# Reordering of the interleaved `MIX` schedule (relative-position fills, FFN, next layer's projections and maxima), with an added activation-table preload

A Trainium2 kernel in raw Bass, reviewed for correctness before it was run.

## The reference

~~~python
import numpy as np
import jax
import jax.numpy as jnp
def _softmax(x, axis=-1):
    return jax.nn.softmax(x, axis=axis)
def _gelu(x):
    return jax.nn.gelu(x, approximate=True)
def _silu(x):
    return jax.nn.silu(x)
def _sigmoid(x):
    return jax.nn.sigmoid(x)
def _layernorm(x, axis=-1, eps=1e-05):
    m = jnp.mean(x, axis=axis, keepdims=True)
    v = jnp.var(x, axis=axis, keepdims=True)
    return (x - m) / jnp.sqrt(v + eps)
def _scatter_add(tgt, idx, src, axis=0):
    return tgt.at[idx].add(src)
def _segment_sum(src, seg, n):
    return jax.ops.segment_sum(src, seg, n)
kernel_name = 'mk_conv_attn_hybrid_d2_conv_nhwc384_r4_0fae6f'
def setup_inputs(seed: int=0):
    np.random.seed(seed)
    _w = jnp.asarray
    def _rec_inputs():
        import jax
        import jax.numpy as jnp
        _gk = jax.random.key(seed)
        x = -0.0005963 + 1.001 * jax.random.normal(jax.random.fold_in(_gk, 1), (8, 32, 32, 96), jnp.float32)
        return x
    x = _rec_inputs()
    def _L0_conv_setup():
        import jax, jax.numpy as jnp
        import numpy as np
        B, H, W, C = (8, 32, 32, 96)
        NH, HD = (6, 16)
        SCALE = HD ** (-0.5)
        def _get_rel_pos(rel_pos, q_size, k_size):
            coords = jnp.arange(q_size)[:, None] - jnp.arange(k_size)[None, :] + (k_size - 1)
            return rel_pos[coords]
        key = jax.random.key(seed)
        ks = jax.random.split(key, 7)
        return {'x': jax.random.normal(ks[0], (B, H, W, C), jnp.float32), 'qkv_w': jax.random.normal(ks[1], (C, 3 * C), jnp.float32) * 0.02, 'qkv_b': jax.random.normal(ks[2], (3 * C,), jnp.float32) * 0.02, 'proj_w': jax.random.normal(ks[3], (C, C), jnp.float32) * 0.02, 'proj_b': jax.random.normal(ks[4], (C,), jnp.float32) * 0.02, 'rel_pos_h': jax.random.normal(ks[5], (2 * H - 1, HD), jnp.float32) * 0.02, 'rel_pos_w': jax.random.normal(ks[6], (2 * W - 1, HD), jnp.float32) * 0.02}
    _L0_conv_all = _L0_conv_setup()
    _L0_conv_in = {k: v for k, v in _L0_conv_all.items() if k in ('qkv_w', 'qkv_b', 'proj_w', 'proj_b', 'rel_pos_h', 'rel_pos_w')}
    del _L0_conv_all
    def _L1_attn_setup():
        import jax, jax.numpy as jnp
        import numpy as np
        import math
        B, T, N_EMBD, N_HEAD = (4, 1024, 96, 6)
        HEAD_DIM = N_EMBD // N_HEAD
        key = jax.random.key(seed)
        k1, k2, k3 = jax.random.split(key, 3)
        x = jax.random.normal(k1, (B, T, N_EMBD), dtype=jnp.float32)
        w_attn = jax.random.normal(k2, (N_EMBD, 3 * N_EMBD), dtype=jnp.float32) * 0.02
        w_proj = jax.random.normal(k3, (N_EMBD, N_EMBD), dtype=jnp.float32) * 0.02
        return {'x': x, 'w_attn': w_attn, 'w_proj': w_proj}
    _L1_attn_all = _L1_attn_setup()
    _L1_attn_in = {k: v for k, v in _L1_attn_all.items() if k in ('w_attn', 'w_proj')}
    del _L1_attn_all
    def _L1_ffn_setup():
        import jax, jax.numpy as jnp
        import numpy as np
        NUM_EXPERTS = 4
        TOP_K = 2
        DIM = 96
        HID = 4 * DIM
        key = jax.random.key(seed)
        ks = jax.random.split(key, 5)
        B, S = (16, 512)
        scale_in = 1.0 / np.sqrt(DIM)
        scale_hid = 1.0 / np.sqrt(HID)
        return {'x': jax.random.normal(ks[0], (B, S, DIM), dtype=jnp.float32), 'gate_w': jax.random.normal(ks[1], (DIM, NUM_EXPERTS), dtype=jnp.float32) * scale_in, 'gate_b': jnp.zeros((NUM_EXPERTS,), dtype=jnp.float32), 'w1': jax.random.normal(ks[2], (NUM_EXPERTS, DIM, HID), dtype=jnp.float32) * scale_in, 'b1': jnp.zeros((NUM_EXPERTS, HID), dtype=jnp.float32), 'w2': jax.random.normal(ks[3], (NUM_EXPERTS, HID, DIM), dtype=jnp.float32) * scale_hid, 'b2': jnp.zeros((NUM_EXPERTS, DIM), dtype=jnp.float32)}
    _L1_ffn_all = _L1_ffn_setup()
    _L1_ffn_in = {k: v for k, v in _L1_ffn_all.items() if k in ('gate_w', 'gate_b', 'w1', 'b1', 'w2', 'b2')}
    del _L1_ffn_all
    return {'x': x, 'L0_conv_qkv_w': _L0_conv_in['qkv_w'], 'L0_conv_qkv_b': _L0_conv_in['qkv_b'], 'L0_conv_proj_w': _L0_conv_in['proj_w'], 'L0_conv_proj_b': _L0_conv_in['proj_b'], 'L0_conv_rel_pos_h': _L0_conv_in['rel_pos_h'], 'L0_conv_rel_pos_w': _L0_conv_in['rel_pos_w'], 'L1_attn_w_attn': _L1_attn_in['w_attn'], 'L1_attn_w_proj': _L1_attn_in['w_proj'], 'L1_ffn_gate_w': _L1_ffn_in['gate_w'], 'L1_ffn_gate_b': _L1_ffn_in['gate_b'], 'L1_ffn_w1': _L1_ffn_in['w1'], 'L1_ffn_b1': _L1_ffn_in['b1'], 'L1_ffn_w2': _L1_ffn_in['w2'], 'L1_ffn_b2': _L1_ffn_in['b2']}
def reference(x, L0_conv_qkv_w, L0_conv_qkv_b, L0_conv_proj_w, L0_conv_proj_b, L0_conv_rel_pos_h, L0_conv_rel_pos_w, L1_attn_w_attn, L1_attn_w_proj, L1_ffn_gate_w, L1_ffn_gate_b, L1_ffn_w1, L1_ffn_b1, L1_ffn_w2, L1_ffn_b2):
    import jax
    import jax.numpy as jnp
    def _L0_conv_ref(x, qkv_w, qkv_b, proj_w, proj_b, rel_pos_h, rel_pos_w):
        import jax, jax.numpy as jnp
        import numpy as np
        B, H, W, C = (8, 32, 32, 96)
        NH, HD = (6, 16)
        SCALE = HD ** (-0.5)
        def _get_rel_pos(rel_pos, q_size, k_size):
            coords = jnp.arange(q_size)[:, None] - jnp.arange(k_size)[None, :] + (k_size - 1)
            return rel_pos[coords]
        b, h, w, c = x.shape
        hw = h * w
        qkv = x.reshape(b, hw, c) @ qkv_w + qkv_b
        qkv = qkv.reshape(b, hw, 3, NH, HD).transpose(2, 0, 3, 1, 4)
        qkv = qkv.reshape(3, b * NH, hw, HD)
        q, k, v = (qkv[0], qkv[1], qkv[2])
        attn = jnp.einsum('bqd,bkd->bqk', q * SCALE, k)
        Rh = _get_rel_pos(rel_pos_h, h, h)
        Rw = _get_rel_pos(rel_pos_w, w, w)
        r_q = q.reshape(b * NH, h, w, HD)
        rel_h = jnp.einsum('bhwc,hkc->bhwk', r_q, Rh)
        rel_w = jnp.einsum('bhwc,wkc->bhwk', r_q, Rw)
        attn = attn.reshape(b * NH, h, w, h, w) + rel_h[:, :, :, :, None] + rel_w[:, :, :, None, :]
        attn = attn.reshape(b * NH, hw, hw)
        attn = jax.nn.softmax(attn, axis=-1)
        out = jnp.einsum('bqk,bkd->bqd', attn, v)
        out = out.reshape(b, NH, h, w, HD).transpose(0, 2, 3, 1, 4).reshape(b, h, w, c)
        return out @ proj_w + proj_b
    def _L1_attn_ref(x, w_attn, w_proj):
        import jax, jax.numpy as jnp
        import numpy as np
        import math
        B, T, N_EMBD, N_HEAD = (4, 1024, 96, 6)
        HEAD_DIM = N_EMBD // N_HEAD
        b, t, c = x.shape
        qkv = x @ w_attn
        q, k, v = jnp.split(qkv, 3, axis=-1)
        q = q.reshape(b, t, N_HEAD, HEAD_DIM)
        k = k.reshape(b, t, N_HEAD, HEAD_DIM)
        v = v.reshape(b, t, N_HEAD, HEAD_DIM)
        scale = 1.0 / math.sqrt(HEAD_DIM)
        att = jnp.einsum('bqhd,bkhd->bhqk', q, k) * scale
        causal = jnp.tril(jnp.ones((t, t), dtype=bool))
        att = jnp.where(causal[None, None], att, jnp.finfo(att.dtype).min)
        att = jax.nn.softmax(att, axis=-1)
        out = jnp.einsum('bhqk,bkhd->bqhd', att, v).reshape(b, t, c)
        return out @ w_proj
    def _L1_ffn_ref(x, gate_w, gate_b, w1, b1, w2, b2):
        import jax, jax.numpy as jnp
        import numpy as np
        NUM_EXPERTS = 4
        TOP_K = 2
        DIM = 96
        HID = 4 * DIM
        scores = jnp.einsum('bsd,de->bse', x, gate_w) + gate_b
        probs = jax.nn.softmax(scores, axis=-1)
        topk_vals, topk_idx = jax.lax.top_k(probs, TOP_K)
        mask = jnp.sum(jax.nn.one_hot(topk_idx, NUM_EXPERTS, dtype=probs.dtype), axis=-2)
        masked = probs * mask
        masked = masked / (jnp.sum(masked, axis=-1, keepdims=True) + 1e-09)
        h = jax.nn.gelu(jnp.einsum('bsd,edh->ebsh', x, w1) + b1[:, None, None, :], approximate=False)
        y = jnp.einsum('ebsh,ehd->ebsd', h, w2) + b2[:, None, None, :]
        out = jnp.einsum('bse,ebsd->bsd', masked, y)
        return out
    def _gn(v, G=32, eps=1e-05):
        B_, H_, W_, C_ = v.shape
        g = v.reshape(B_, H_, W_, G, C_ // G)
        m = jnp.mean(g, axis=(1, 2, 4), keepdims=True)
        s = jnp.var(g, axis=(1, 2, 4), keepdims=True)
        return ((g - m) / jnp.sqrt(s + eps)).reshape(v.shape)
    def _ln_c(v, eps=1e-06):
        m = jnp.mean(v, axis=-1, keepdims=True)
        s = jnp.var(v, axis=-1, keepdims=True)
        return (v - m) / jnp.sqrt(s + eps)
    def _ln_t(v, eps=1e-05):
        m = jnp.mean(v, axis=-1, keepdims=True)
        s = jnp.var(v, axis=-1, keepdims=True)
        return (v - m) / jnp.sqrt(s + eps)
    def _to_tokens(v):
        B_, H_, W_, C_ = v.shape
        return v.reshape(B_, H_ * W_, C_)
    def _from_tokens(t, like):
        return t.reshape(like.shape)
    x = x + _L0_conv_ref(_gn(x), L0_conv_qkv_w, L0_conv_qkv_b, L0_conv_proj_w, L0_conv_proj_b, L0_conv_rel_pos_h, L0_conv_rel_pos_w)
    t = _to_tokens(x)
    t = t + _L1_attn_ref(_ln_t(t), L1_attn_w_attn, L1_attn_w_proj)
    t = t + _L1_ffn_ref(_ln_t(t), L1_ffn_gate_w, L1_ffn_gate_b, L1_ffn_w1, L1_ffn_b1, L1_ffn_w2, L1_ffn_b2)
    x = _from_tokens(t, x)
    return x
_drawn_inputs = setup_inputs
def setup_inputs(seed=0):
    import zlib
    import numpy as np
    out = dict(_drawn_inputs(seed))
    spreads = {'L1_ffn_gate_b': (0.0, 0.1), 'L1_ffn_b1': (0.0, 0.1), 'L1_ffn_b2': (0.0, 0.1)}
    factors = {'L0_conv_qkv_w': 6.966,
     'L0_conv_qkv_b': 3.371,
     'L0_conv_proj_w': 5.133,
     'L0_conv_rel_pos_h': 8.0,
     'L0_conv_rel_pos_w': 8.0,
     'L1_attn_w_attn': 4.666,
     'L1_attn_w_proj': 4.416}
    for name, (base, spread) in spreads.items():
        noise = np.random.default_rng([zlib.crc32(name.encode()), seed]).standard_normal(out[name].shape)
        drawn = base * np.exp(spread * noise) if base else spread * noise
        out[name] = jnp.asarray(drawn.astype(out[name].dtype))
    for name, factor in factors.items():
        out[name] = (out[name] * factor).astype(out[name].dtype)
    return out
~~~

## The kernel before

This version passed the check below.

Parts that the change does not touch are left out, as marked.

~~~python
from contextlib import ExitStack
import concourse.bass as bass
from concourse import mybir
F32 = mybir.dt.float32
F32R = mybir.dt.float32r
BF16 = mybir.dt.bfloat16
ALU = mybir.AluOpType
ACT = mybir.ActivationFunctionType
AX = mybir.AxisListType.X
B, HS, WS, C = 8, 32, 32, 96
T = HS * WS
NH, HD = 6, 16
P = 128
NT = T // P
HALF = 512
NC = T // HALF
PAIRS = NH // 2
NE, HID = 4, 384
HJ = HID // P
GROUP = C // 32
SCALE = HD ** -0.5
BIG = 1.0e30
WIN = 2 * HS - 1
GN_EPS, LN_EPS, GATE_EPS = 1e-5, 1e-5, 1e-9
REL_STEP = 4
REL_FILLS = HS // REL_STEP
ATT_FILLS = NH * NT
Q_SLOTS = (0, 0, 1, 1, 0, 2)
K_SLOTS = (0, 1, 0, 1, 2, 0)
C_ID, C_GRP, C_TIE, C_S1, C_S2, C_END = 0, 128, 224, 240, 241, 242
STAGES = ("p_gn", "p_qkv0", "gn", "attn1", "p_rel", "lead", "turn", "attn0", "qkv0", "attn0b", "norm", "mix")
LEAD = 8
def max_cols(layer, t, kc):
    return max(0, min(HALF, (t + 1) * P - kc * HALF)) if layer else HALF
def max_steps(layer, heads):
    return [(h, t, kc) for h in heads for t in range(NT) for kc in range(NC) if max_cols(layer, t, kc)]
MAX_STEPS = {"attn0": max_steps(0, range(2, NH)), "attn1": max_steps(1, range(2, NH)), "lead": max_steps(0, range(2))}
PER_PAIR = [len(MAX_STEPS[s]) // (PAIRS - 1) for s in ("attn0", "attn1")]
LEAD_EARLY = 8
MAXES = [("max", i) for i in range(2 * NT)]
MIX = ([("val0", 0), ("val0", 1)] + [("rel", g) for g in range(6)]
       + [("ln", 0), ("gate", 0), ("up", 0), ("up", 1), ("den", 0), ("down", 0), ("up", 2), ("rel", 6), ("down", 1), ("res", 0),
          ("up", 3), ("down", 2), ("rel", 7), ("up", 4), ("down", 3), ("nrm", 0), ("back", 0), ("up", 5), ("down", 4),
          ("up", 6), ("tr", 0), ("down", 5), ("up", 7), ("qk", 0), ("qk", 1), ("down", 6), ("val", 0), ("lev", 0), ("val", 1),
          ("back", 1), ("up", 8), ("down", 7), ("up", 9), ("down", 8), ("up", 10), ("back", 2), ("down", 9)]
       + MAXES[:2] + [("up", 11)] + MAXES[2:4] + [("down", 10)] + MAXES[4:6] + [("down", 11)] + MAXES[6:8] + [("back", 3)]
       + MAXES[8:])
def there(stage, kind):
    if stage in ("p_gn", "p_qkv0", "p_rel"):
        return kind == "first"
    if stage in ("gn", "qkv0", "rel"):
        return kind in ("first", "second", "body")
    if stage in ("attn1", "turn", "norm", "a"):
        return kind != "first"
    return kind != "last"
def parts(kind):
    return [p for p in ("rel", "a", "next_mix") if there(p, kind)]
def part_of(what):
    return "a" if what[0] in ("up", "down", "back", "gate") else "rel" if what[0] in ("rel", "val0") else "next_mix"
def steps(stage, kind):
    return [x for x in MIX if part_of(x) in parts(kind)]
def fills(stage, kind):
    return [x for x in steps(stage, kind) if x[0] in ("up", "rel", "max", "res", "tr", "qk", "val", "val0")]
def by_act(what):
    return what[0] in ("up", "tr", "val", "val0")
_ATT = {"attn0": 1, "attn1": 1}
_PROJ = {"norm": 1, "next_mix": 1}
_DEN = {"turn": 1, "next_mix": 1}
_GN = {"p_gn": 1, "gn": 1}
_QKV0 = {"p_qkv0": 1, "qkv0": 1}
_LEVELS = {"p_qkv0": 2, "qkv0": 2, "next_mix": 2}
_NORMS = {**_GN, **_PROJ}
INCS = {
    "xt_in": {"gn": 16}, "x0_in": {"attn0": 16}, "out_done": {"a": 16},
    "gstat": _GN, "xnt_gn": _GN,
    "var_ready": _NORMS, "ln_var": _NORMS, "rs0": _NORMS,
    "t_full": {"p_qkv0": 4, "attn1": ATT_FILLS, "p_rel": REL_FILLS, "attn0": 2 * NT, "qkv0": 2,
               "attn0b": ATT_FILLS - 2 * NT, "rel": REL_FILLS + 2, "a": NE * HJ, "next_mix": 6 + 2 * NT},
    "s_full": {**{s: len(m) for s, m in MAX_STEPS.items()}, "norm": 4, "a": 2 * NE},
    "m_full": {"attn1": PAIRS, "lead": 1, "attn0": PAIRS - 1, "a": 1},
    "gsum_full": _GN, "gsum_free": _GN,
    "y_full": {"a": NE},
    "o_free": {s: PAIRS for s in _ATT},
    "lvl1": _LEVELS, "lvl2": _LEVELS, "lvl3": {"p_qkv0": 2, "qkv0": 2, "next_mix": 1},
    "lvl3_k1": {"next_mix": 1}, "wide3": {"p_qkv0": 2, "qkv0": 2},
    "spill_q": {"p_qkv0": 32, "qkv0": 32, "next_mix": 16}, "spill_k": {"p_qkv0": 32, "qkv0": 32, "next_mix": 16},
    "qr_in": {"p_qkv0": 96, "qkv0": 96}, "ab_in": {"p_qkv0": 384, "qkv0": 384},
    "l1_in": {"next_mix": 192}, "l1_first": {"next_mix": 192},
    "rel_lead": {"p_rel": 2 * REL_FILLS, "rel": 2 * REL_FILLS},
    "rowmax": {"attn1": PAIRS - 1, "lead": 1, "attn0": PAIRS - 1},
    "negmax_in": {"attn1": 16 * PAIRS, "lead": 16, "attn0": 16 * (PAIRS - 1)},
    "p_used": {s: ATT_FILLS for s in _ATT},
    "h_used": {"a": NE * (HJ - 1)},
    "au_in": {s: 128 * PAIRS for s in _ATT},
    "lnl": _DEN, "il0": _DEN, "att_ready": _DEN, "xn_tok_ready": _PROJ,
    "gate_max_ready": {"a": 1}, "gate_exp_ready": {"a": 1},
    "pool_chain": {"turn": 4},
    "dve_chain": {"p_gn": 8, "gn": 8, "norm": 8, "a": 12, "next_mix": 10},
}
for _r in "tsmy":
    INCS[f"{_r}_free"] = dict(INCS[f"{_r}_full"])
INCS["ta_free"] = {"p_qkv0": 2, "rel": 2, "a": NE * HJ, "next_mix": 3}
INCS["t_free"] |= {"p_qkv0": 2, "rel": REL_FILLS, "a": 0, "next_mix": 3 + 2 * NT}
START = 2
def kind_of(it):
    if it is None:
        return "first"
    return "body" if not isinstance(it, int) else {0: "second", B - 2: "pre"}.get(it, "last")
def incs(sem, stage, kind):
    table = INCS[sem]
    if stage == "mix":
        return sum(table.get(p, 0) for p in parts(kind))
    return table.get(stage, 0) if there(stage, kind) else 0
def before(sem, stage, kind):
    return sum(incs(sem, s, kind) for s in STAGES[:STAGES.index(stage)])
def total(sem, kind):
    return before(sem, "mix", kind) + incs(sem, "mix", kind)
PER = {s: total(s, "body") for s in INCS}
def upto(sem, it, stage, n):
    kind = kind_of(it)
    here = START + before(sem, stage, kind) + n
    if it is None:
        return here
    here += total(sem, "first")
    if kind == "second":
        return here
    if kind == "last":
        return here + total(sem, "second") + (B - 3) * PER[sem] + total(sem, "pre")
    return it * PER[sem] + (total(sem, "second") - PER[sem] + here)
def att_t(layer, n):
    return ("attn0b", n - 2 * NT) if layer == 0 and n >= 2 * NT else (f"attn{layer}", n)
def att_m(layer, p):
    return ("attn1", p) if layer else ("attn0", p - 1) if p else ("lead", 0)
def next_layer0(it):
    return kind_of(it) in ("first", "second", "body")
def next_lead(it):
    return kind_of(it) != "last"
def t_slot(stage, n):
    return n % 2
def s_bank(stage, n):
    return n % 2
def q_from(layer, kt):
    return kt * P if layer else 0
def build(nc, x_tok, x_t, consts, hots, masks, w_qkv0, b_qkv0, w_p0, b_p0, rel_h, rel_w, w_qkv1, w_p1, gate_w, gate_b,
          w1, b1, w2, b2, out):
    with ExitStack() as ctx:
        def sb(name, shape, dt=F32):
            return ctx.enter_context(nc.sbuf_tensor(name, shape, dt))
        def ps(name, shape):
            return ctx.enter_context(nc.psum_tensor(name, shape, F32))
        sems = {n: ctx.enter_context(nc.semaphore(n)) for n in INCS}
        xt_in = sems["xt_in"]
        x0_in = sems["x0_in"]
        out_done = sems["out_done"]
        gstat = sems["gstat"]
        xnt_gn = sems["xnt_gn"]
        var_ready = sems["var_ready"]
        ln_var = sems["ln_var"]
        rs0 = sems["rs0"]
        t_full = sems["t_full"]
        s_full = sems["s_full"]
        m_full = sems["m_full"]
        y_full = sems["y_full"]
        o_free = sems["o_free"]
        lvl1 = sems["lvl1"]
        lvl2 = sems["lvl2"]
        lvl3 = sems["lvl3"]
# ... lines 168 to 195 left out
        const_in = ctx.enter_context(nc.semaphore("const_in"))
        setup = ctx.enter_context(nc.semaphore("setup"))
        first_x = ctx.enter_context(nc.semaphore("first_x"))
# ... lines 199 to 258 left out
        scr = nc.dram_tensor("scr", [C, 2, 3, T], BF16).ap()
        scr32 = nc.dram_tensor("scr32", [C, 4, T], F32).ap()
        scr_d = scr.rearrange("(h d) s l t -> d s l h t", d=HD)
        scr1 = nc.dram_tensor("scr1", [C, 2, 3, T], BF16).ap()
# ... lines 263 to 371 left out
        def _(pe):
# ... lines 373 to 376 left out
            def take_mixed(it, stage, what):
# ... lines 378 to 385 left out
                return psT[:, t_slot(stage, n), :]
            def qk(layer, o, s):
                k, w, x = C + 1 - layer, wqkv[layer], (xg, xnt)[layer]
                for c in range(NC):
                    last = mm(o[0:C, c * HALF:(c + 1) * HALF], w[0:k, s * C:(s + 1) * C],
                              x[0:k, c * HALF:(c + 1) * HALF], start=True, stop=True)
                last.then_inc(t_full, 1)
            def val(layer, o, half):
                k, w, x = C + 1 - layer, wqkv[layer], (xg, xnt)[layer]
                for i in range(4):
# ... lines 396 to 515 left out
            def tr_norm(it):
                pe.wait_ge(xn_tok_ready, upto("xn_tok_ready", it, "norm", 1))
                for b in range(NC):
# ... lines 519 to 522 left out
                    last.then_inc(s_full, 1)
            def res(it, stage, layer):
                k = C + 1 - layer
                pe.wait_ge(att_ready, upto("att_ready", it, stage, 1))
                o = take_mixed(it, stage, ("res", layer))
                for t in range(NT):
                    a = (t // 4) * HALF + (t % 4) * C
                    last = mm(o[:, a:a + C], att[0:k, t * P:(t + 1) * P], wp[layer][0:k, :], start=True, stop=True)
                last.then_inc(t_full, 1)
            def tr(it, stage, layer):
                pe.wait_ge(xn_tok_ready, upto("xn_tok_ready", it, stage, 1))
                o = take_mixed(it, stage, ("tr", layer))
                for t in range(NT):
                    last = mm(o[0:C, t * P:(t + 1) * P], xn_tok[:, t, :], ident, is_transpose=True, start=True,
                              stop=True)
                last.then_inc(t_full, 1)
            def gate_scores(it):
# ... lines 540 to 543 left out
                last.then_inc(m_full, 1)
            def up(it, stage, n):
                o, (x, j) = take_mixed(it, stage, ("up", n)), divmod(n, HJ)
                a = x * HID + j * P
                for c in range(NC):
                    last = mm(o[:, c * HALF:(c + 1) * HALF], w1s[:, a:a + P], xf[:, c * HALF:(c + 1) * HALF],
                              start=True, stop=True)
                last.then_inc(t_full, 1)
            def down(it, stage, n):
                x, j = divmod(n, HJ)
                if j == 0:
                    pe.wait_ge(s_free, upto("s_free", it, stage, 2 * x))
                fs = fills(stage, kind_of(it))
                written = len([f for f in fs[:fs.index(("up", n)) + 1] if by_act(f)])
                pe.wait_ge(ta_free, upto("ta_free", it, stage, written))
                for c in range(NC):
# ... lines 560 to 563 left out
                    elif c == NC - 1:
                        last.then_inc(h_used, 1)
            def back(it, stage, x):
                i = x
                pe.wait_ge(s_free, upto("s_free", it, stage, 2 * i + 2))
# ... lines 569 to 590 left out
            def mix(it):
                for what, n in steps("mix", kind_of(it)):
                    if what == "gate":
                        gate_scores(it)
                    elif what == "val0":
                        val(0, take_mixed(it, "mix", (what, n)), n)
                    elif what == "rel":
                        if n == 0:
                            pe.wait_ge(qr_in, upto("qr_in", it, "mix", 0))
                        bias(take_mixed(it, "mix", (what, n)), n)
                    elif what == "up":
                        up(it, "mix", n)
                    elif what == "down":
                        down(it, "mix", n)
                    elif what == "back":
                        back(it, "mix", n)
                    elif what == "res":
                        res(it, "mix", n)
                    elif what == "tr":
                        tr(it, "mix", n)
                    elif what == "qk":
                        if n == 0:
                            fs = fills("mix", kind_of(it))
                            written = len([f for f in fs[:fs.index(("tr", 0)) + 1] if by_act(f)])
                            pe.wait_ge(ta_free, upto("ta_free", it, "mix", written))
                        qk(1, take_mixed(it, "mix", ("qk", n)), n)
                    elif what == "val":
                        val(1, take_mixed(it, "mix", ("val", n)), n)
                    elif what == "max":
                        if n == 0:
# ... lines 621 to 625 left out
            def next_qkv(it, st, first=None):
# ... lines 627 to 629 left out
                pe.wait_ge(xnt_gn, upto("xnt_gn", it, "gn" if st == "qkv0" else "p_gn", 1))
                qk(0, take_t(it, st, 0), 0)
                maxima(0, 2)
                qk(0, take_t(it, st, 1), 1)
                maxima(2, LEAD)
                if st == "p_qkv0":
                    for b in range(2):
                        val(0, take_t(it, st, 2 + b), b)
                    pe.wait_ge(ta_free, upto("ta_free", it, st, 2))
            def prologue():
# ... lines 640 to 677 left out
        def _(act):
            A = nc.scalar.activation
            def rstd_guess(it, stage, v, lnv, y):
# ... lines 681 to 683 left out
                A(y, lnv, ACT.Exp, scale=-0.5).then_inc(rs0, 1)
            def exp_table():
                nc.scalar.preload_act_table_set("natural_log_exp_and_others")
            def levels_a(it, stage, layer, s):
                n = s if layer == 0 else fills(stage, kind_of(it)).index(("qk", s))
                if s == 0:
                    act.wait_ge(spill_q, upto("spill_q", it, stage, 0))
                    act.wait_ge(spill_k, upto("spill_k", it, stage, 0))
                act.wait_ge(t_full, upto("t_full", it, stage, n + 1))
                A(split[:, s, 0, :], psT[0:C, t_slot(stage, n), :], ACT.Copy, scale=(1.0, SCALE)[s]).then_inc(lvl1, 1)
            def keep_values(it, stage, layer, b):
                n = 2 + b if stage == "p_qkv0" else fills(stage, kind_of(it)).index(("val" if layer else "val0", b))
                act.wait_ge(t_full, upto("t_full", it, stage, n + 1))
                A(vs[layer][:, 4 * b:4 * b + 4, :, 0:HD],
                  psT[:, t_slot(stage, n), 0:4 * C].rearrange("p (t h d) -> p t h d", t=4, h=NH),
                  ACT.Copy).then_inc(ta_free, 1)
            def levels_b(it, stage, layer, s):
                freed = s + 1
                if layer == 1:
                    fs = fills(stage, kind_of(it))
                    freed = len([f for f in fs[:fs.index(("qk", s)) + 1] if not by_act(f)])
                act.wait_ge(t_free, upto("t_free", it, stage, freed))
                A(split[:, s, 1, :], res_of[s][0:C, :], ACT.Copy).then_inc(lvl2, 1)
            def levels_c(it, stage, s):
                act.wait_ge(lvl1, upto("lvl1", it, stage, s + 1))
                A(wide[:, 2 * s, :], split[:, s, 0, :], ACT.Copy)
                act.wait_ge(lvl3, upto("lvl3", it, stage, s + 1))
                A(wide[:, 2 * s + 1, :], split[:, s, 2, :], ACT.Copy).then_inc(wide3, 1)
            def neg_max(it, layer, p):
                ms, n = att_m(layer, p)
                act.wait_ge(m_full, upto("m_full", it, ms, n + 1))
                act.wait_ge(negmax_in, upto("negmax_in", it, ms, 16 * max(p - 1, 0) if layer else 0))
                A(negm[layer][:, p % 2, :], psM[0:2 * NT, 0:P], ACT.Copy, scale=-1.0).then_inc(m_free, 1)
                act.wait_ge(m_free, upto("m_free", it, ms, n + 1))
                row = (qb_raw, qr)[layer][C:C + 1, 2 * p:2 * p + 2, :]
                act.dma_start(row.rearrange("o h (t q) -> o (h t) q", q=P),
                              negm_raw[layer][:, p % 2, :]).then_inc(negmax_in, 16)
            def attention(it, layer):
                st = f"attn{layer}"
                def evacuate(p):
                    if layer == 0 and p == 0 and it is not None:
                        act.wait_ge(att_ready, upto("att_ready", it, "attn0", 0))
                    act.wait_ge(p_used, upto("p_used", it, st, 2 * NT * (p + 1)))
                    act.wait_ge(au_in, upto("au_in", it, st, 0))
                    A(ot[:, p, :], psO, ACT.Copy).then_inc(o_free, 1)
                if layer == 1:
                    neg_max(it, 1, 0)
                    exp_table()
                for p in range(PAIRS):
                    next_q = layer == 0 and next_layer0(it)
                    if next_q and p == 1:
                        for s in range(2):
                            levels_a(it, "qkv0", 0, s)
                    for kt in range(NT):
                        for hh in range(2):
                            n = (p * NT + kt) * 2 + hh
                            ts, m = att_t(layer, n)
                            act.wait_ge(t_full, upto("t_full", it, ts, m + 1))
                            act.wait_ge(p_used, upto("p_used", it, st, max(n - 3, 0)))
                            q0 = q_from(layer, kt)
                            A(probs[:, n % 4, q0:T], psT[:, t_slot(ts, m), q0:T], ACT.Exp).then_inc(t_free, 1)
                        if kt == 0 and p >= 1:
                            evacuate(p - 1)
                        if kt == NT - 2 and p + 1 < PAIRS:
                            neg_max(it, layer, p + 1)
                        elif kt == NT - 2 and layer == 1 and next_lead(it):
                            neg_max(it, 0, 0)
                        if kt == 1 and p == 1 and layer == 1 and next_layer0(it):
                            rstd_guess(it, "gn", gm[:, 3:4], gm[:, 4:5], gm[:, 5:6])
                        if kt == 2 and p == 0 and layer == 0 and it is not None:
                            den(it, "turn")
                        if layer == 0 and p == PAIRS - 1 and it is not None and kt == 2:
                            rstd_guess(it, "norm", sm[:, 5, :], sm[:, 6, :], sm[:, 7, :])
                        if next_q and p == 1 and kt in (0, 1):
                            levels_b(it, "qkv0", 0, kt)
                        if next_q and p == 1 and kt == 3:
                            levels_c(it, "qkv0", 0)
                        if next_q and p == 2 and kt == 1:
                            levels_c(it, "qkv0", 1)
                evacuate(PAIRS - 1)
            def den(it, stage):
                act.wait_ge(au_in, upto("au_in", it, stage, 0))
                act.wait_ge(lvl3, upto("lvl3", it, stage, 0))
                A(il[:, :], lb[:, :], ACT.Ln).then_inc(lnl, 1)
                act.wait_ge(lnl, upto("lnl", it, stage, 1))
                A(il[:, :], il[:, :], ACT.Exp, scale=-1.0).then_inc(il0, 1)
            def rel(it, stage, g, fill):
                if g == 0:
                    act.wait_ge(spill_q, upto("spill_q", it, stage, 0))
                    act.wait_ge(spill_k, upto("spill_k", it, stage, 0))
                act.wait_ge(t_full, upto("t_full", it, stage, fill + 1))
                rows, cols = rel_views(qa, 64, g, psT[:, t_slot(stage, fill), :])
                A(rows[0], rows[1], ACT.Copy).then_inc(rel_lead, 1)
                A(cols[0], cols[1], ACT.Copy).then_inc(rel_lead, 1)
            def tr(it, stage, layer):
                n = fills(stage, kind_of(it)).index(("tr", layer))
                act.wait_ge(t_full, upto("t_full", it, stage, n + 1))
                A(xnt[0:C, :], psT[0:C, t_slot(stage, n), :], ACT.Copy).then_inc(ta_free, 1)
            def gelu(it, stage, n):
                fill = fills(stage, kind_of(it)).index(("up", n))
                used = n - 4
                done = used // HJ
                if done >= 0 and used % HJ == HJ - 1:
                    act.wait_ge(s_full, upto("s_full", it, stage, 2 * (done + 1)))
                elif done >= 0:
                    act.wait_ge(h_used, upto("h_used", it, stage, (HJ - 1) * done + used % HJ + 1))
                act.wait_ge(t_full, upto("t_full", it, stage, fill + 1))
                A(hbuf[:, n % 4, :], psT[:, t_slot(stage, fill), :], ACT.Gelu).then_inc(ta_free, 1)
            def expert_out(it, stage, x):
                i = x
                act.wait_ge(y_full, upto("y_full", it, stage, i))
                for c in range(NC):
                    act.wait_ge(s_full, upto("s_full", it, stage, 2 * i + c + 1))
                    A(yt[:, c * HALF:(c + 1) * HALF], psS[0:C, c, :], ACT.Identity,
                      bias=b2s[:, x:x + 1]).then_inc(s_free, 1)
            def mix(it):
                for what, n in steps("mix", kind_of(it)):
                    if what == "gate":
                        act.wait_ge(gate_max_ready, upto("gate_max_ready", it, "mix", 1))
                        A(g4[:, 1], g4[:, 0], ACT.Exp).then_inc(gate_exp_ready, 1)
                    elif what == "val0":
                        keep_values(it, "mix", 0, n)
                    elif what == "rel":
                        rel(it, "mix", n, fills("mix", kind_of(it)).index((what, n)))
                    elif what == "up":
                        gelu(it, "mix", n)
                    elif what == "down" and n % HJ == HJ - 1:
                        expert_out(it, "mix", n // HJ)
                    elif what == "ln":
                        den(it, "mix")
                    elif what == "nrm":
                        exp_table()
                        rstd_guess(it, "mix", sm[:, 5, :], sm[:, 6, :], sm[:, 7, :])
                    elif what == "tr":
                        tr(it, "mix", n)
                    elif what == "qk":
                        levels_a(it, "mix", 1, n)
                    elif what == "val":
                        keep_values(it, "mix", 1, n)
                    elif what == "lev":
                        for s in range(2):
                            levels_b(it, "mix", 1, s)
            act.wait_ge(const_in, 16 * len(loads))
            act.wait_ge(setup, n_setup)
            exp_table()
            rstd_guess(None, "p_gn", gm[:, 3:4], gm[:, 4:5], gm[:, 5:6])
            for s in range(2):
                levels_a(None, "p_qkv0", 0, s)
            for b in range(2):
                keep_values(None, "p_qkv0", 0, b)
            for s in range(2):
                levels_b(None, "p_qkv0", 0, s)
            for s in range(2):
                levels_c(None, "p_qkv0", s)
            for g in range(REL_FILLS):
                rel(None, "p_rel", g, g)
            rstd_guess(None, "gn", gm[:, 3:4], gm[:, 4:5], gm[:, 5:6])
            neg_max(None, 0, 0)
            attention(None, 0)
            mix(None)
            attention(0, 1)
            attention(0, 0)
            mix(0)
            with act.Fori(1, B - 2) as it:
                attention(it, 1)
                attention(it, 0)
                mix(it)
            attention(B - 2, 1)
            attention(B - 2, 0)
            mix(B - 2)
            attention(B - 1, 1)
            den(B - 1, "turn")
            rstd_guess(B - 1, "norm", sm[:, 5, :], sm[:, 6, :], sm[:, 7, :])
            mix(B - 1)
        @block.gpsimd
        def _(pool):
            def level3(it, stage):
                for s in range(1 if stage == "mix" else 2):
                    pool.wait_ge(lvl2, upto("lvl2", it, stage, s + 1))
                    nc.gpsimd.tensor_tensor(split[:, s, 2, :], res_of[s][0:C, :], split[:, s, 1, :],
                                            ALU.subtract).then_inc(lvl3, 1)
            def den(it):
                g = nc.gpsimd
                pool.wait_ge(il0, upto("il0", it, "turn", 1))
                g.tensor_tensor(lb[:, :], lb[:, :], il[:, :], ALU.mult).then_inc(pool_chain, 1)
                pool.wait_ge(pool_chain, upto("pool_chain", it, "turn", 1))
                g.tensor_tensor(lb[:, :], lb[:, :], il[:, :], ALU.mult).then_inc(pool_chain, 1)
                g.tensor_tensor(att[0:C, :], il[:, :], il[:, :], ALU.add).then_inc(pool_chain, 1)
                pool.wait_ge(pool_chain, upto("pool_chain", it, "turn", 3))
                g.tensor_tensor(il[:, :], att[0:C, :], lb[:, :], ALU.subtract).then_inc(pool_chain, 1)
                pool.wait_ge(pool_chain, upto("pool_chain", it, "turn", 4))
                g.tensor_tensor(att[0:C, :], il[:, :], au[:, :], ALU.mult).then_inc(att_ready, 1)
            level3(None, "p_qkv0")
            level3(None, "qkv0")
            level3(None, "mix")
            den(0)
            level3(0, "qkv0")
            level3(0, "mix")
            with pool.Fori(1, B - 2) as it:
                den(it)
                level3(it, "qkv0")
                level3(it, "mix")
            den(B - 2)
            level3(B - 2, "mix")
            den(B - 1)
        @block.vector
        def _(dve):
            V = nc.vector
            done = [0]
            def ready(ins):
                done[0] += 1
                ins.then_inc(setup, 1)
                dve.wait_ge(setup, done[0])
            dve.wait_ge(const_in, 16 * len(loads))
            hot = resid[0:2 * HS, :]
            ready(V.tensor_copy(ident_b[:, :], ident))
            ready(V.tensor_copy(mask_q[:, :], probs[:, 0, 0:P]))
            ready(V.tensor_copy(mask_k[:, :], probs[:, 0, P:2 * P]))
            for h in range(NH):
                ready(V.tensor_copy(ka[64:128, h, :], hot))
                ready(V.tensor_copy(kb[0:64, h, :], hot))
            for ones in (kr[C:C + 1, :, :], kb[C:C + 1, :, :].bitcast(F32), xnt[C:C + 1, :],
                         xg[C:C + 1, :], xf[C:C + 1, :], att[C:C + 1, :],
                         vs[0][:, :, :, HD:2 * HD], vs[1][:, :, :, HD:2 * HD]):
                ready(V.memset(ones, 1.0))
            ready(V.memset(mx[0][:, :, :, :], -BIG))
            ready(V.memset(mx[1][:, :, :, :], -BIG))
            ready(V.tensor_copy(rell[:, :, :], relf[:, :, :]))
            ready(V.scalar_tensor_tensor(out=relr[:, :, :], in0=rell[:, :, :], scalar=cst[0:C, C_S1:C_S1 + 1],
                                         in1=relf[:, :, :], op0=ALU.mult, op1=ALU.add))
            ready(V.tensor_copy(rell[:, :, :], relr[:, :, :]))
            ready(V.scalar_tensor_tensor(out=relt[:, :, :], in0=rell[:, :, :], scalar=cst[0:C, C_S2:C_S2 + 1],
                                         in1=relr[:, :, :], op0=ALU.mult, op1=ALU.add))
            while done[0] < n_setup:
                ready(V.memset(gden[:, 3, :], 1.0))
            assert done[0] == n_setup, done[0]
            count = {}
            def link(it, stage, ins):
                key = (kind_of(it), stage)
                count[key] = count.get(key, 0) + 1
                ins.then_inc(dve_chain, 1)
                dve.wait_ge(dve_chain, upto("dve_chain", it, stage, count[key]))
            def newton(it, stage, v, y, tmp, out):
                dve.wait_ge(rs0, upto("rs0", it, stage, 1))
                link(it, stage, V.tensor_tensor(tmp, y, y, ALU.mult))
                link(it, stage, V.tensor_tensor(tmp, tmp, v, ALU.mult))
                link(it, stage, V.tensor_scalar(tmp, tmp, -0.5, 1.5, ALU.mult, ALU.add))
                link(it, stage, V.tensor_tensor(out, y, tmp, ALU.mult))
            def group_stats(it, st):
                if st == "p_gn":
# ... lines 934 to 957 left out
            def residual(it, stage, layer, s):
                n = s if layer == 0 else fills(stage, kind_of(it)).index(("qk", s))
                dve.wait_ge(lvl1, upto("lvl1", it, stage, s + 1))
                if layer == 0 and s == 1:
# ... lines 962 to 965 left out
            def maxima(it, st, fills):
                layer = 1 if st == "attn1" else 0
                for fill in fills:
# ... lines 969 to 973 left out
                    if (fill + 1) % PER_PAIR[layer] == 0:
                        dve.wait_ge(s_free, upto("s_free", it, st, fill + 1))
                        dve.wait_ge(m_full, upto("m_full", it, st, max(p - 1, 0)))
                        V.tensor_tensor(mrow[:, p % 2, :], mx[layer][:, p % 2, :, 0], mx[layer][:, p % 2, :, 1],
                                        ALU.max).then_inc(rowmax, 1)
            def den(it, st):
                dve.wait_ge(il0, upto("il0", it, st, 1))
                link(it, st, V.tensor_tensor(lb[:, :], lb[:, :], il[:, :], ALU.mult))
                link(it, st, V.scalar_tensor_tensor(out=il[:, :], in0=lb[:, :], scalar=2.0, in1=il[:, :],
                                                op0=ALU.subtract, op1=ALU.mult))
                V.scalar_tensor_tensor(out=att[0:C, :], in0=il[:, :], scalar=-1.0, in1=au[:, :], op0=ALU.mult,
                                       op1=ALU.mult).then_inc(att_ready, 1)
            def res(it, st, layer):
                old, new = ((x0, x1), (x1, x2))[layer]
                new_b, old_b = (x[:, :, :].rearrange("p (b t) c -> p b (t c)", b=NC) for x in (new, old))
                if layer == 0:
                    dve.wait_ge(x0_in, upto("x0_in", it, st, 0))
                    n = fills(st, kind_of(it)).index(("res", layer))
                    dve.wait_ge(t_full, upto("t_full", it, st, n + 1))
                    o = psT[:, t_slot(st, n), :].rearrange("p (b r) -> p b r", b=NC)[:, :, 0:4 * C]
# ... lines 994 to 1014 left out
                V.tensor_scalar(sm[:, 5, :], sm[:, 4, :], LN_EPS, None, ALU.add).then_inc(var_ready, 1)
            def nrm(it, st, layer):
                new = (x1, x2)[layer]
                newton(it, st, sm[:, 5, :], sm[:, 7, :], sm[:, 9, :], sm[:, 10, :])
# ... lines 1019 to 1065 left out
            def norm(it):
                res(it, "norm", 1)
                nrm(it, "norm", 1)
                for b in range(NC):
                    dve.wait_ge(s_full, upto("s_full", it, "norm", 2 + b + 1))
                    V.tensor_copy(xf[0:C, b * HALF:(b + 1) * HALF], psS[0:C, b, :]).then_inc(s_free, 1)
            def rel(it, stage, g, fill):
                o = psT[:, t_slot(stage, fill), :]
                views = zip(rel_views(qa, 64, g, o), rel_views(qb, 0, g, o))
# ... lines 1075 to 1078 left out
            def mix(it):
                st = "mix"
                for what, n in steps(st, kind_of(it)):
                    if what == "gate":
                        gates(it)
                        dve.wait_ge(m_free, upto("m_free", it, st, 1))
                    elif what == "rel":
                        rel(it, st, n, fills(st, kind_of(it)).index((what, n)))
                    elif what == "back":
                        expert_add(it, st, n)
                    elif what == "den":
                        den(it, st)
                    elif what == "res":
                        res(it, st, n)
                    elif what == "nrm":
                        nrm(it, st, n)
                    elif what == "qk":
                        residual(it, st, 1, n)
                    elif what == "lev":
                        dve.wait_ge(lvl2, upto("lvl2", it, st, 2))
                        V.tensor_tensor(split[:, 1, 2, :], res_of[1][0:C, :], split[:, 1, 1, :],
# ... lines 1100 to 1127 left out
            for g in range(REL_FILLS):
                rel(None, "p_rel", g, g)
            group_stats(None, "gn")
            group_norm(None, "gn")
# ... lines 1132 to 1171 left out
def kernel(x, L0_conv_qkv_w, L0_conv_qkv_b, L0_conv_proj_w, L0_conv_proj_b, L0_conv_rel_pos_h, L0_conv_rel_pos_w,
# ... lines 1173 to 1176 left out
    def table(r):
        return np.tile(np.asarray(r)[::-1].T, (len(K_SLOTS), 1))
# ... lines 1179 to 1193 left out
    args = [nc.dram_tensor(n, a.shape, mybir.dt.from_np(a.dtype), kind="ExternalInput").ap()
            for n, a in arrays.items()]
    out = nc.dram_tensor("out", (B, P, NT, C), F32, kind="ExternalOutput").ap()
# ... lines 1197 to 1201 left out
~~~

## The change

The mix stage runs three independent pieces of work: the layer-0 relative-position bias of a coming item, the four-expert FFN of the current item, and the residual, norm, QKV and first row maxima of the next item. The change spreads the FFN's `up` and `down` steps among the `rel` fills from the start, and brings the residual/norm/QKV chain forward so that its DRAM round trip is covered by later FFN work. The gate and the transposes back to tokens move later, and the maxima are interleaved with the last experts. GELUs now run before the `ln` step, so an `exp_table()` call is added there to bring back the set that holds both Ln and Exp.

~~~diff
--- before.py
+++ after.py
@@ -37,15 +37,15 @@
 MAX_STEPS = {"attn0": max_steps(0, range(2, NH)), "attn1": max_steps(1, range(2, NH)), "lead": max_steps(0, range(2))}
 PER_PAIR = [len(MAX_STEPS[s]) // (PAIRS - 1) for s in ("attn0", "attn1")]
 LEAD_EARLY = 8
 MAXES = [("max", i) for i in range(2 * NT)]
-MIX = ([("val0", 0), ("val0", 1)] + [("rel", g) for g in range(6)]
-       + [("ln", 0), ("gate", 0), ("up", 0), ("up", 1), ("den", 0), ("down", 0), ("up", 2), ("rel", 6), ("down", 1), ("res", 0),
-          ("up", 3), ("down", 2), ("rel", 7), ("up", 4), ("down", 3), ("nrm", 0), ("back", 0), ("up", 5), ("down", 4),
-          ("up", 6), ("tr", 0), ("down", 5), ("up", 7), ("qk", 0), ("qk", 1), ("down", 6), ("val", 0), ("lev", 0), ("val", 1),
-          ("back", 1), ("up", 8), ("down", 7), ("up", 9), ("down", 8), ("up", 10), ("back", 2), ("down", 9)]
-       + MAXES[:2] + [("up", 11)] + MAXES[2:4] + [("down", 10)] + MAXES[4:6] + [("down", 11)] + MAXES[6:8] + [("back", 3)]
-       + MAXES[8:])
+MIX = ([("val0", 0), ("val0", 1), ("rel", 0), ("up", 0), ("rel", 1), ("up", 1), ("rel", 2), ("down", 0), ("rel", 3), ("ln", 0),
+        ("up", 2), ("rel", 4), ("down", 1), ("den", 0), ("rel", 5), ("up", 3), ("res", 0), ("down", 2), ("rel", 6), ("up", 4),
+        ("nrm", 0), ("down", 3), ("rel", 7), ("tr", 0), ("up", 5), ("qk", 0), ("qk", 1), ("val", 0), ("lev", 0), ("val", 1),
+        ("up", 6), ("down", 4), ("up", 7), ("gate", 0), ("down", 5), ("up", 8), ("down", 6), ("back", 0), ("down", 7), ("up", 9),
+        ("back", 1)]
+       + MAXES[:2] + [("down", 8)] + MAXES[2:4] + [("up", 10)] + MAXES[4:6] + [("down", 9), ("back", 2)] + MAXES[6:8]
+       + [("up", 11)] + MAXES[8:10] + [("down", 10)] + MAXES[10:12] + [("down", 11), ("back", 3)] + MAXES[12:])
 def there(stage, kind):
     if stage in ("p_gn", "p_qkv0", "p_rel"):
         return kind == "first"
     if stage in ("gn", "qkv0", "rel"):
@@ -809,8 +809,9 @@
                         gelu(it, "mix", n)
                     elif what == "down" and n % HJ == HJ - 1:
                         expert_out(it, "mix", n // HJ)
                     elif what == "ln":
+                        exp_table()
                         den(it, "mix")
                     elif what == "nrm":
                         exp_table()
                         rstd_guess(it, "mix", sm[:, 5, :], sm[:, 6, :], sm[:, 7, :])
~~~

## The check

The check is the build for the chip, then a run in the instruction-level simulator with its race detector on. The run must end, and the outputs must be finite and agree with the reference within bounds. The ways it can end:

A. it passes
B. a data race: two accesses to the same memory (SBUF, PSUM or DRAM) that nothing orders, a PSUM bank conflict among them
C. a semaphore race: a wait that different increments can meet, or an increment or clear that is not ordered with a wait and can change what the wait sees
D. deadlock or hang: instructions wait on each other for ever, whether the build finds the cycle, the simulator stops, or the run times out
E. NaN or inf turns up in an output or on the way
F. wrong values: finite, but they differ from the reference by more than the check allows
G. a read of memory that was never written or still holds another tile's data, or an access out of bounds
H. the build refuses the kernel: no space, an operand or instruction that the hardware rules do not allow, or a check of the builder such as low-precision accumulation
I. the chip stops the program with an error

## The review, before the run

PE, Act and DVE each walk the same `MIX` list in order and skip the entries they have no part in. The reorder is therefore safe only if no engine blocks on something that another engine does later in the list and cannot reach until the first engine goes on.

**Completeness.** All entries are present once: 2 `val0`, 8 `rel`, 12 `up`, 12 `down`, 4 `back`, 16 `max` and the single steps. A body trip has 10 + 12 + 22 = 44 fills, matching `t_full`. The totals in `INCS` are unchanged.

**psT slots.** Fill indices and free counts come from `fills(...)`, so they follow the new order. `t_free` is raised by DVE and `ta_free` by Act within mix. The first two and last two fills keep their identity in every kind that has a following stage. No fault seen.

**hbuf ring of 4.** `gelu(n)` needs `down(n-4)`. up4 follows down0, up5 down1, up6 down2, up7 down3, up8 down4, up9 down5, up10 down6 and up11 down7. Every `down(n)` also follows its `up(n)`. Safe in isolation.

**Layer chain.** ln, den, res, nrm, tr, qk, val, lev, max stay in that order. `rel` 0 still comes before `ln`, so the spill waits are kept. In `mix(None)`, which has no FFN part, this order runs through.

**dve_chain.** `link` counts in trace order, so moving `gate` after `nrm` renumbers consistently.

**Activation tables.** `ln` now follows GELUs and has its `exp_table()`. The gate's Exp also follows GELUs without a preload. The Trainium skill's ScalarE page on activation LUTs says the back end puts a load before any activation that needs one. That costs time, not correctness.

**psS, yt and the transposes back.** This is the least trustworthy place. Three waits link them:

- PE `down`, when `j == 0`: `pe.wait_ge(s_free, upto("s_free", it, stage, 2 * x))`.
- Act `expert_out(x)`, run at `down` 3x+2: `act.wait_ge(y_full, upto("y_full", it, stage, i))`, so that `yt` is not overwritten before the previous `back` has read it.
- PE `back(x)` waits for `s_free` 2x+2. Its body is partly left out, but `y_full` has `{"a": NE}`, one increment per `back`.

Counting from the start of the stage, expert 0 is fine. down2 fills psS, `expert_out(0)` waits for `y_full` +0 and raises `s_free` to +2, and down3 (x = 1) passes at +2.

For expert 1 the new order is `("down", 5), ("up", 8), ("down", 6), ("back", 0)`:

- Act reaches down5 and runs `expert_out(1)`, which waits for `y_full` +1. Only PE's `back(0)` gives that.
- PE finishes down5 and up8 (its slot was freed by gelu 6), then reaches down6. There n = 6, x = 2, j = 0, so it waits for `s_free` +4.
- `s_free` stands at +2. The other two increments are those of `expert_out(1)`.
- `back(0)` comes after down6 in PE's own stream, so PE cannot reach it.

PE waits for Act and Act waits for PE. DVE goes on to `expert_add(0)` and also waits for `y_full`. No other increment of `s_free` belongs to mix: `"a": 2 * NE` = 8, all from the four `expert_out` calls.

The old list had `("back", 0)` before `("down", 4)`, so `y_full` was at +1 before PE could block at down6. The rule is that `back(x)` must come before `down(3x+6)`. The new list breaks it for x = 0 only: back1 precedes down9, and back2 follows down9 but precedes down10 and down11. For x = 1, down9 waits for `s_free` +6 from `expert_out(2)`, which needs back1, already issued.

The first trip with an FFN part is `mix(0)`, kind "second". The cycle involves no data, so it closes on that first trip, before the `Fori` loop. Before it, the visible code shows no unordered access. Sharing of PSUM between the gate scores and the `back` output cannot be seen, but PE never reaches `back(0)`.

Chances: A 3%, B 3%, C 1%, D 90%, E 0.5%, F 1%, G 0.5%, H 1%, I 0%.
Forecast: D.

## The result

The version failed with a data race.

~~~text
RaceCondition: Single-core race (core 0)
READ(xf) without proper synchronization with prior op WRITE(xf) which is DVE instruction #443, but this READ is only synchronized with DVE instructions through #442.
Prior Instruction I-10259 : DVE TensorCopy wait:S[s_full]>=245 out=[dt.float32@xf_set:[[1024, 96], [1, 512]]] in=[dt.float32@psS_set:[[1024, 96], [1, 512]]]  update:S[s_free]++1
Current Instruction I-2654 :  PE Matmult wait:S[ta_free]>=11 out=[dt.float32@psT_set+1024:[[2048, 128], [1, 512]]] in=[dt.float32@xf_set:[[1024, 97], [1, 512]], dt.float32@w1s_set:[[1536, 97], [1, 128]]] start_tensor_calc=True stop_tensor_calc=True tile_size=(128, 128) tile_position=(0, 0) 
~~~

## The repair

A later version passed the same check. Against the failing version:

~~~diff
--- before.py
+++ after.py
@@ -35,19 +35,19 @@
 def max_steps(layer, heads):
     return [(h, t, kc) for h in heads for t in range(NT) for kc in range(NC) if max_cols(layer, t, kc)]
 MAX_STEPS = {"attn0": max_steps(0, range(2, NH)), "attn1": max_steps(1, range(2, NH)), "lead": max_steps(0, range(2))}
 PER_PAIR = [len(MAX_STEPS[s]) // (PAIRS - 1) for s in ("attn0", "attn1")]
 LEAD_EARLY = 8
 MAXES = [("max", i) for i in range(2 * NT)]
 MIX = ([("val0", 0), ("val0", 1), ("rel", 0), ("up", 0), ("rel", 1), ("up", 1), ("rel", 2), ("down", 0), ("rel", 3), ("ln", 0),
         ("up", 2), ("rel", 4), ("down", 1), ("den", 0), ("rel", 5), ("up", 3), ("res", 0), ("down", 2), ("rel", 6), ("up", 4),
         ("nrm", 0), ("down", 3), ("rel", 7), ("tr", 0), ("up", 5), ("qk", 0), ("qk", 1), ("val", 0), ("lev", 0), ("val", 1),
-        ("up", 6), ("down", 4), ("up", 7), ("gate", 0), ("down", 5), ("up", 8), ("down", 6), ("back", 0), ("down", 7), ("up", 9),
+        ("up", 6), ("gate", 0), ("down", 4), ("up", 7), ("back", 0), ("down", 5), ("up", 8), ("down", 6), ("up", 9), ("down", 7),
         ("back", 1)]
        + MAXES[:2] + [("down", 8)] + MAXES[2:4] + [("up", 10)] + MAXES[4:6] + [("down", 9), ("back", 2)] + MAXES[6:8]
        + [("up", 11)] + MAXES[8:10] + [("down", 10)] + MAXES[10:12] + [("down", 11), ("back", 3)] + MAXES[12:])
 def there(stage, kind):
     if stage in ("p_gn", "p_qkv0", "p_rel"):
         return kind == "first"
     if stage in ("gn", "qkv0", "rel"):
         return kind in ("first", "second", "body")
     if stage in ("attn1", "turn", "norm", "a"):
@@ -537,18 +537,20 @@
                               stop=True)
                 last.then_inc(t_full, 1)
             def gate_scores(it):
                 pe.wait_ge(s_free, upto("s_free", it, "mix", 0))
                 pe.wait_ge(m_free, upto("m_free", it, "mix", 0))
                 for t in range(NT):
                     last = mm(psM[:, t * NE:(t + 1) * NE], xf[:, t * P:(t + 1) * P], gw[:, :], start=True, stop=True)
                 last.then_inc(m_full, 1)
             def up(it, stage, n):
+                if n == 0:
+                    pe.wait_ge(s_free, upto("s_free", it, stage, 0))
                 o, (x, j) = take_mixed(it, stage, ("up", n)), divmod(n, HJ)
                 a = x * HID + j * P
                 for c in range(NC):
                     last = mm(o[:, c * HALF:(c + 1) * HALF], w1s[:, a:a + P], xf[:, c * HALF:(c + 1) * HALF],
                               start=True, stop=True)
                 last.then_inc(t_full, 1)
             def down(it, stage, n):
                 x, j = divmod(n, HJ)
                 if j == 0:
~~~

## Which parts matter

Each of these was run through the same check:

- only the part of the repair at lines 44 to 44 (from `("up", 6), ("down", 4), ("up", 7), ("gate", 0), ("down", 5), ("up", 8)`) of the failing version: failed with a data race, as before
- only the part of the repair at lines 546 to 546 (from `o, (x, j) = take_mixed(it, stage, ("up", n)), divmod(n, HJ)`) of the failing version: deadlocked ("DeadlockException: Deadlock detected! / simulate(): machine quiescent with 6 timeline(s) still parked — deadlock: /   core 0 I-10381: parked on SemWait { wait: SyncWait { sync_type: semaphore, id: 113, ant_name: Some("y_full"), wait_mode: sem_ge_imm, wait_value: Some(3), wait_reg: None }, receive_overhead_ns: 11 }")

## Why

**The lines.** In `norm`, DVE fills `xf` from `psS`: `V.tensor_copy(xf[0:C, b * HALF:(b + 1) * HALF], psS[0:C, b, :]).then_inc(s_free, 1)`. PE reads `xf` in `gate_scores` and in `up`. Of these two, only `gate_scores` waits for the copies: `pe.wait_ge(s_free, upto("s_free", it, "mix", 0))`. `up` has no `s_free` wait of its own.

The old `MIX` had `("gate", 0), ("up", 0)`, so the gate's wait covered every later `up`. The new list puts `("up", 0)` fourth and the gate after `("up", 7)`. The next `s_free` wait in PE's stream is in `down(0)`, after `up(0)` and `up(1)`.

**The message, counted out.**
- The write waits for `s_full` 245. START is 2. The first kind gives 32 (lead) + 64 (attn0) = 96. Item 0 gives 48 + 32 + 64 = 144 before norm. That makes 242, and `2 + b + 1` with b = 0 gives 245. It is the copy of columns 0 to 511 in `norm(0)`.
- The read takes `w1s` at offset 0, so it is `up(0)`. It writes psT slot 1, and its fill index in the kinds that have rel fills is 3 (val0, val0, rel, up).
- Its wait is `ta_free` 11 = 2 + 7 (first kind) + 2 (the two val0 evacuations). This is `mix(0)`.

The fills before `up(0)` do not help. Its slot was last held by val0 1, which Act frees through `ta_free`. No increment that DVE makes after the copies reaches PE by then. In mixes with rel fills, `rel` 1 reuses the slot of `rel` 0, which DVE counts free after `norm`. So `up(1)` should be ordered there, although `take_mixed` is left out. The pre and last kinds have no rel fills to give that order (not run).

**The repair.** The added lines `if n == 0:` / `pe.wait_ge(s_free, upto("s_free", it, stage, 0))` remove the race. The value for item 0 is 242 + 4 = 246, and the second `xf` copy raises the count to it. Later `s_free` increments come from `expert_out`, which needs later PE work, so nothing else can meet the wait early. It is a real ordering and does not merely silence the checker.

**The other fault.** The change to the `MIX` line has nothing to do with the race: alone, it failed with the race as before. It removes a deadlock that the race had hidden.
- In the failing list, PE runs down5, up8, down6 and then back0. Act runs `expert_out(1)` at down5.
- Act waits there for `y_full` +1, which back0 gives.
- PE stands at down6, before back0, waiting for `s_free` +4. The last two of those increments come from `expert_out(1)`.

With only the wait added, the run deadlocked on `y_full` at 3 = START 2 + 1. The repaired list has `("back", 0)` before `("down", 5)`, so `back(0)` now precedes `down(6)`. Both parts are needed. Within that line, the gate stands ahead of back0 in both lists, so its move is not what breaks the cycle. The swap of `up` 9 and `down` 7 matters to neither fault by the hbuf and `s_free` counts; neither was run by itself.

**Not settled.** The deadlock text does not say which engine I-10381 is on. DVE #442 comes directly before that copy, so it is the last DVE compute instruction of `nrm`, whose line is left out. Putting the gate back ahead of `up` 0 should also order the reads (not run).

## On a chip

Yes, it can do harm: the Trainium skill's architecture page says that the engines are ordered only by semaphores and that unsynchronised access to one memory is a real hazard. If PE reached `up(0)` before the DVE copies finished, part of expert 0's hidden layer could be computed from an earlier item's `xf`, or for item 0 from rows that no printed line had written before, with no error raised. How often timing would expose it is not shown; the deadlock behind it, by the code's own waits, would hang every run.

## The review in hindsight

The review found a real fault, the cycle of down6, `expert_out(1)` and back0, and counted it correctly. The run with only the added wait deadlocked at the `y_full` value it implies. The fault comes later in PE's stream, however, and the race at `up(0)` stops the check first.

The step that went wrong is "Before it, the visible code shows no unordered access." The review had followed `psT`, `hbuf`, `psS` and `yt`, but never asked who writes `xf` and what makes PE wait for it. It mentioned the gate's move only for `dve_chain` numbering and the activation table.

The printed code was enough to point to it, although the body of `take_mixed` is left out. `norm` ends with the copy into `xf` and `then_inc(s_free, 1)`, and `gate_scores` opens with the only +0 wait on that count that stood before the `up` steps. `up` has none. Comparing `("gate", 0), ("up", 0)` in the old list with `("up", 0)` fourth in the new one shows that the wait was left behind. `by_act` shows that both val0 slots are freed by Act, so the psT handshake carries no DVE order to `up(0)`.

The condition "safe only if no engine blocks on something that another engine does later in the list and cannot reach until the first engine goes on" is right as far as it goes, but too narrow when taken alone. It tests for deadlock and not for an order that one step had borrowed from another.

## What to carry to other kernels

When steps of a static schedule are reordered, list for each step the waits inside its own function and the buffers it reads and writes. A step whose input is covered only by a wait in an earlier step loses that order as soon as the two change places. Check this separately from deadlock, since one reorder can cause both, as the runs of parts show here. When two faults are present, place both in the engine's stream, because the one met first can decide what the check reports, as it did here.
